# A change to a kernel

A Trainium2 kernel in Tile for eight cores. Each change is traced through the code before it is run; then its result is given, and at the end why.

## The inputs

From the reference program:

~~~python
kernel_name = 'mk_cond_seq_d2_seqx_r2_c563f6'
~~~

The reference program's inputs, by name, type and shape, before any split over the cores:

~~~text
x: bfloat16 [8, 512, 512]
cond_2048: bfloat16 [8, 1024]
mask_BxSx1_fk1: bfloat16 [8, 512, 1]
mask_BxS_ff1: bfloat16 [8, 512]
L0_cond_ln_w: bfloat16 [512]
L0_cond_ln_b: bfloat16 [512]
L0_cond_Wq: bfloat16 [512, 512]
L0_cond_bq: bfloat16 [512]
L0_cond_Wk: bfloat16 [512, 512]
L0_cond_bk: bfloat16 [512]
L0_cond_Wv: bfloat16 [512, 512]
L0_cond_bv: bfloat16 [512]
L0_cond_W_emb: bfloat16 [1024, 1024]
L0_cond_b_emb: bfloat16 [1024]
L0_cond_ln2_w: bfloat16 [512]
L0_cond_ln2_b: bfloat16 [512]
L0_cond_W_out: bfloat16 [512, 512]
L0_cond_b_out: bfloat16 [512]
L1_cond_norm_w: bfloat16 [512]
L1_cond_norm_b: bfloat16 [512]
L1_cond_q_w: bfloat16 [512, 512]
L1_cond_q_b: bfloat16 [512]
L1_cond_k_w: bfloat16 [512, 512]
L1_cond_k_b: bfloat16 [512]
L1_cond_v_w: bfloat16 [512, 512]
L1_cond_v_b: bfloat16 [512]
L1_cond_emb_w: bfloat16 [1024, 1024]
L1_cond_emb_b: bfloat16 [1024]
L1_cond_sb_norm_w: bfloat16 [512]
L1_cond_sb_norm_b: bfloat16 [512]
L1_cond_out_w: bfloat16 [512, 512]
L1_cond_out_b: bfloat16 [512]
~~~

## The kernel

This version passes the check below. Parts that the changes do not touch are left out, as marked.

~~~python
from concourse import bass, mybir
from concourse.libnrt import PhysicalAddress, get_dma_mask_from_physical, logical_to_physical_core_id
BF = mybir.dt.bfloat16
F32 = mybir.dt.float32
ALU = mybir.AluOpType
ACTF = mybir.ActivationFunctionType
AX = mybir.AxisListType
P = 128
T = 512
D = 512
NT = 4
EPS = 1e-5
def input_shard_spec():
    b = ("core_a", "core_b", "hbm")
    return {
        "x": (b, None, None),
        "cond_2048": (b, None),
        "mask_BxSx1_fk1": (b, None, None),
        "mask_BxS_ff1": (b, None),
    }
SAFE_LO, SAFE_HI = 1e-30, 1e30
SAFE_SCORE2 = 3600.0
def kernel(tc, ins, outs):
    nc = tc.nc
    out = outs[0]
    V, S, G, PE = nc.vector, nc.scalar, nc.gpsimd, nc.tensor
    branch_engines = [mybir.EngineType.PE, mybir.EngineType.DVE, mybir.EngineType.Activation]
    import contextlib
    with contextlib.ExitStack() as ctx:
        cst = ctx.enter_context(tc.sbuf_pool(name="cst", bufs=1))
# ... lines 31 to 33 left out
        fbk = ctx.enter_context(tc.sbuf_pool(name="fbk", bufs=1))
        psA = ctx.enter_context(tc.psum_pool(name="psA", bufs=2))
        psB = ctx.enter_context(tc.psum_pool(name="psB", bufs=4))
        def bank(dt=F32):
            if dt == F32:
                return psB.tile([P, 512], F32, name="bk", tag="bk")
            return psB.tile([P, 1024], BF, name="bkh", tag="bk")
        x_sb = act.tile([P, NT, D], BF, name="x_sb")
# ... lines 42 to 45 left out
        def load_rows(rows, names, eng, pos):
            p0 = 0
            for name in names:
# ... lines 49 to 56 left out
                p0 += r
            return p0
        rowsA = cst.tile([16, P], BF, name="rowsA")
        rowsB = cst.tile([64, P], BF, name="rowsB")
        NA = load_rows(rowsA, ["L0_cond_ln_w", "L0_cond_ln_b", "mask_BxSx1_fk1", "L0_cond_bq"], nc.scalar, 0)
        def load_w(name, eng, pieces=2, tag=None):
            w = wp.tile([P, 4, D], BF, name="w_" + name, tag=tag or name)
            src = ins[name].rearrange("(c p) d -> p c d", p=P)
            step = 4 // pieces
            for i in range(pieces):
                eng.dma_start(out=w[:, i * step:(i + 1) * step, :], in_=src[:, i * step:(i + 1) * step, :])
            return w
        def load_bc(ap, name, eng):
            t_ = cst.tile([P, D], BF, name=name)
            eng.dma_start(out=t_[:], in_=ap.to_broadcast([P, D]))
            return t_
        wk0 = load_w("L0_cond_Wk", nc.sync)
        m0bc = load_bc(ins["mask_BxSx1_fk1"].rearrange("o s q -> o (s q)"), "m0bc", nc.sync)
        wv0 = load_w("L0_cond_Wv", nc.sync, 1)
        bv0 = load_bc(ins["L0_cond_bv"].rearrange("(o d) -> o d", o=1), "bv0", nc.sync)
        wq0 = load_w("L0_cond_Wq", nc.sync, 1)
        bo0 = load_bc(ins["L0_cond_b_out"].rearrange("(o d) -> o d", o=1), "bo0", nc.sync)
        m1bc = load_bc(ins["mask_BxS_ff1"][:, :], "m1bc", nc.sync)
        bv1 = load_bc(ins["L1_cond_v_b"].rearrange("(o d) -> o d", o=1), "bv1", nc.sync)
        NB = load_rows(rowsB, ["mask_BxS_ff1", "cond_2048", "L0_cond_ln2_w", "L0_cond_ln2_b", "L0_cond_b_emb",
                               "L1_cond_norm_w", "L1_cond_norm_b", "L1_cond_q_b", "L1_cond_k_b",
                               "L1_cond_sb_norm_w", "L1_cond_sb_norm_b", "L1_cond_emb_b"], nc.sync, NA)
        def load_emb(name, eng):
            w = wp.tile([P, 8, 2 * D], BF, name="we_" + name)
            src = ins[name].rearrange("(c p) d -> p c d", p=P)
            for i in range(4):
                eng.dma_start(out=w[:, 2 * i:2 * i + 2, :], in_=src[:, 2 * i:2 * i + 2, :])
            return w
        we0 = load_emb("L0_cond_W_emb", nc.sync)
        wo0 = load_w("L0_cond_W_out", nc.sync, 1)
        bq0r = cst.tile([1, D], BF, name="bq0r")
        nc.sync.dma_start(out=bq0r[:], in_=ins["L0_cond_bq"].rearrange("(o d) -> o d", o=1))
        wv1 = load_w("L1_cond_v_w", nc.sync, 1)
        wq1 = load_w("L1_cond_q_w", nc.sync, 1)
        wk1 = load_w("L1_cond_k_w", nc.sync, 1)
        bo1 = load_bc(ins["L1_cond_out_b"].rearrange("(o d) -> o d", o=1), "bo1", nc.sync)
        we1 = load_emb("L1_cond_emb_w", nc.sync)
        wo1 = load_w("L1_cond_out_w", nc.sync, 1, "L0_cond_Wk")
        region1 = tc.manual_schedule(engines={mybir.EngineType.PE, mybir.EngineType.Activation, mybir.EngineType.DVE,
                                              mybir.EngineType.Pool})
        ctx1 = contextlib.ExitStack()
        ctx1.enter_context(region1)
        warm = cst.tile([P, D], BF, name="warm")
        V.memset(warm[:], 0.0)
        mhalf = cst.tile([P, NT], F32, name="mhalf")
        V.memset(mhalf[:], -0.5)
        ones1 = cst.tile([1, P], BF, name="ones1")
        V.memset(ones1[:], 1.0)
        onesc = cst.tile([P, 1], BF, name="onesc")
        V.memset(onesc[:], 1.0)
        mean = cst.tile([P, P], BF, name="mean")
        V.memset(mean[:], 1.0 / P)
        tiny = cst.tile([P, 1], F32, name="tiny")
        S.activation(out=tiny[:], in_=mhalf[:, 0:1], func=ACTF.Exp)
        ident = cst.tile([P, P], BF, name="ident")
        G.memset(ident[:], 1.0)
        G.affine_select(out=ident[:], in_=ident[:], compare_op=ALU.is_equal, fill=0.0, base=0,
                        pattern=[[-1, P]], channel_multiplier=1)
        pair = cst.tile([P, 2], BF, name="pair")
# ... lines 121 to 123 left out
        heads = cst.tile([P, 4], BF, name="heads")
# ... lines 125 to 127 left out
        att_bd = cst.tile([P, 4, P], BF, name="att_bd")
        V.memset(att_bd[:], 0.0)
        def keep_busy(n):
            wps = bank()
            for i in range(n):
                PE.matmul(wps[:], lhsT=warm[:, :P], rhs=warm[:], start=True, stop=True)
        keep_busy(13)
        colA = cst.tile([P, NA], F32, name="colA")
        colB = cst.tile([P, NB], F32, name="colB")
        def columns(rows, n, col):
            colp = bank(BF)
            PE.transpose(colp[:, :n], rows[:n, :], ident[:n, :n])
            S.activation(out=col[:], in_=colp[:, :n], func=ACTF.Copy)
        def cvs(name):
            a, r = where[name]
            return colA[:, a:a + r] if a < NA else colB[:, a - NA:a - NA + r]
        def cv(name, c):
            return cvs(name)[:, c:c + 1]
        class Norm:
            def __init__(self, src, z, tag, zsrc=None, chunks=1):
                self.src, self.z, self.tag, self.chunks = src, z, tag, chunks
                self.zsrc = src if zsrc is None else zsrc
                self.st = rot.tile([P, chunks, 6], F32, name="stt", tag="stt" + tag)
                join(self)
            def moments(self):
                for k in range(self.chunks):
                    self.chunk(k)
            def chunk(self, k):
                w = D // self.chunks
                V.bn_stats(out=self.st[:, k, :], in_=self.src[:, k * w:(k + 1) * w])
            def gathered(self):
                V.bn_aggr(out=self.mv, in_=self.st[:])
            def apply(self):
                V.tensor_scalar(out=self.z, in0=self.zsrc, scalar1=self.mv[:, 0:1], scalar2=self.rs, op0=ALU.subtract, op1=ALU.mult)
        def join(*norms):
            n, tag = len(norms), norms[0].tag
            mv = rot.tile([P, n, 2], F32, name="mv", tag="mv%d" % n + tag)
            rs = rot.tile([P, n], F32, name="rs", tag="rs%d" % n + tag)
            for i, n_ in enumerate(norms):
                n_.all_mv, n_.all_rs = mv, rs
                n_.mv, n_.rs = mv[:, i, :], rs[:, i:i + 1]
        def rstd(norm):
            V.tensor_scalar(out=norm.all_rs[:], in0=norm.all_mv[:, :, 1], scalar1=EPS, scalar2=None, op0=ALU.add)
            G.tensor_tensor(out=norm.all_rs[:], in0=norm.all_rs[:], in1=mhalf[:, :norm.all_rs.shape[1]], op=ALU.pow)
        def stats(*norms):
            join(*norms)
            for f in (Norm.moments, Norm.gathered):
                for n_ in norms:
                    f(n_)
            rstd(norms[0])
        def turned(z, tiles):
            wd = P * len(tiles)
            tps = [bank(BF), bank(BF)]
            for i, t in enumerate(tiles):
                for c in range(4):
                    o = (c % 2) * wd + i * P
                    PE.transpose(tps[c // 2][:, o:o + P], z[:, t, c * P:(c + 1) * P], ident[:])
            return tps
        def transposed(z, w, b, dst, tiles, only_dve=False):
            wd = P * len(tiles)
            n0 = tiles[0] * P
            tps = turned(z, tiles)
            for c in (0, 2, 1, 3):
                src = tps[c // 2][:, (c % 2) * wd:(c % 2 + 1) * wd]
                d = dst[:, c, n0:n0 + wd]
                if c < 2 or only_dve:
                    V.tensor_scalar(out=d, in0=src, scalar1=w(c), scalar2=b(c), op0=ALU.mult, op1=ALU.add)
                else:
                    S.activation(out=d, in_=src, func=ACTF.Identity, scale=w(c), bias=b(c))
        def mask_weight(mbc, name, tag):
            mm = cst.tile([P, 1], F32, name="mm" + tag)
            V.tensor_reduce(out=mm[:], in_=mbc[:], axis=AX.X, op=ALU.max)
            em = cst.tile([P, NT], F32, name="em" + tag)
            V.tensor_scalar(out=em[:], in0=cvs(name), scalar1=mm[:], scalar2=1e6, op0=ALU.subtract, op1=ALU.mult)
            emb = cst.tile([P, NT], BF, name="embb" + tag)
            S.activation(out=emb[:], in_=em[:], func=ACTF.Exp)
            emv = cst.tile([P, NT], F32, name="emv" + tag)
            V.tensor_tensor(out=emv[:], in0=emb[:], in1=cvs(name), op=ALU.mult)
            return mm, emb, emv
        def value_bias(bv, emv, tag):
            bvm = act.tile([P, NT, D], BF, name="bvm" + tag, tag="bvm" + tag)
            for t in range(NT):
                G.tensor_tensor(out=bvm[:, t, :], in0=bv[:], in1=emv[:, t:t + 1].to_broadcast([P, D]), op=ALU.mult)
            return bvm
        def all_true(good, n, total, tag):
            rows = good.shape[0]
            fp = bank()
            PE.matmul(fp[0:1, :n], lhsT=onesc[:rows, :], rhs=good, start=True, stop=True)
            cnt = cst.tile([1, 1], F32, name="cnt" + tag)
            V.tensor_reduce(out=cnt[:], in_=fp[0:1, :n], axis=AX.X, op=ALU.add)
            flag = cst.tile([1, 1], mybir.dt.int32, name="flag" + tag)
            V.tensor_scalar(out=flag[:], in0=cnt[:], scalar1=total - 0.5, scalar2=None, op0=ALU.is_lt)
            return flag
        def unsafe(flag, label, engines=branch_engines):
            return tc.If(nc.values_load(flag[0:1, 0:1], engines=engines, min_val=0, max_val=1), label=label, preferred_fallthrough_block=False)
        def with_bias(src, bo, tag):
            xb = act.tile([P, NT - 1, D], BF, name="xb" + tag, tag="xb")
            for t in range(NT - 1):
                G.tensor_tensor(out=xb[:, t, :], in0=src[:, t, :], in1=bo[:], op=ALU.add)
            return xb
        z0 = act.tile([P, NT, D], BF, name="z0", tag="z")
        xnT = act.tile([P, 4, T], BF, name="xnT", tag="xnT")
        ek = act.tile([P, NT, D], BF, name="ek", tag="e1")
        vv = act.tile([P, NT, D], BF, name="vv", tag="e3")
        eqT = act.tile([P, 4, T], BF, name="eqT", tag="e2")
        sums = cst.tile([P, 36], F32, name="sums")
        rec = cst.tile([P, 36], F32, name="rec")
        y0 = act.tile([P, NT, D], BF, name="y0", tag="e4")
        lnw, lnb = (lambda c: cv("L0_cond_ln_w", c)), (lambda c: cv("L0_cond_ln_b", c))
        def key(t):
            kp = bank()
            for c in range(4):
                PE.matmul(kp[:], lhsT=xnT[:, c, t * P:(t + 1) * P], rhs=wk0[:, c, :], start=(c == 0), stop=(c == 3))
            S.activation(out=ek[:, t, :], in_=kp[:], func=ACTF.Exp)
        def query(j):
            qp = bank()
            for c in range(4):
                PE.matmul(qp[:], lhsT=wq0[:, c, j * P:(j + 1) * P], rhs=xnT[:, c, :], start=(c == 0), stop=(c == 3))
            S.activation(out=eqT[:, j, :], in_=qp[:], func=ACTF.Exp, bias=cv("L0_cond_bq", j))
        def value0(t):
            vp = bank()
            for c in range(4):
                PE.matmul(vp[:], lhsT=xnT[:, c, t * P:(t + 1) * P], rhs=wv0[:, c, :], start=(c == 0), stop=(c == 3))
            V.scalar_tensor_tensor(out=vv[:, t, :], in0=vp[:], scalar=emv0[:, t:t + 1], in1=bvm0[:, t, :], op0=ALU.mult, op1=ALU.add)
        n0 = [Norm(x_sb[:, t, :], z0[:, t, :], "a%d" % t) for t in range(NT)]
# ... lines 253 to 284 left out
        V.tensor_copy(out=sums[:, 0:4], in_=sp[:, 0:4])
        V.reciprocal(out=rec[:, 0:4], in_=sums[:, 0:4])
# ... lines 287 to 292 left out
        sig = cst.tile([P, 8], F32, name="sig")
        S.activation(out=sig[:], in_=cvs("cond_2048"), func=ACTF.Tanh, scale=0.5)
        V.tensor_scalar(out=sig[:], in0=sig[:], scalar1=1.0, scalar2=0.5, op0=ALU.add, op1=ALU.mult)
        silb = cst.tile([P, 8], BF, name="silb")
        V.tensor_tensor(out=silb[:], in0=sig[:], in1=cvs("cond_2048"), op=ALU.mult)
        query(1)
        def mix_k():
            ap_ = bank()
            for j in range(4):
                for t in range(NT):
                    PE.matmul(ap_[:, j * P:(j + 1) * P], lhsT=ek[:, t, j * P:(j + 1) * P], rhs=vv[:, t, j * P:(j + 1) * P],
                              start=(t == 0), stop=(t == 3))
            ap3 = ap_[:].rearrange("p (j l) -> p j l", j=4)
            for hh in range(2):
                sl = slice(64 * hh, 64 * hh + 64)
                V.tensor_tensor(out=att_bd[sl, :, sl], in0=ap3[sl, :, sl],
                                in1=rec[sl, 0:4].unsqueeze(2).to_broadcast([64, 4, 64]), op=ALU.mult)
        def mixed(t):
            yp = bank()
            for j in range(4):
                PE.matmul(yp[:, j * P:(j + 1) * P], lhsT=eqT[:, j, t * P:(t + 1) * P], rhs=att_bd[:, j, :], start=True, stop=True)
            V.tensor_tensor(out=y0[:, t, :].rearrange("p (h d) -> p h d", h=8), in0=yp[:].rearrange("p (h d) -> p h d", h=8),
                            in1=rec[:, 4 + 8 * t:12 + 8 * t].unsqueeze(2).to_broadcast([P, 8, 64]), op=ALU.mult)
        mix_k()
        query(2)
        query(3)
        va = act.tile([P, NT, 16, 33], BF, name="va")
        for t in range(NT):
            G.tensor_copy(out=va[:, t, :, 32:33], in_=em1[:, t:t + 1].unsqueeze(2).to_broadcast([P, 16, 1]))
        keep_busy(2)
        sq_ = bank()
        for j in range(4):
            for t in range(NT):
                o = t * 8 + 2 * j
                PE.matmul(sq_[:, o:o + 2], lhsT=eqT[:, j, t * P:(t + 1) * P], rhs=pair[:], start=True, stop=True)
        V.tensor_copy(out=sums[:, 4:36], in_=sq_[:, 0:32])
        good = cst.tile([P, 36], BF, name="good")
        low = cst.tile([P, 36], BF, name="low")
        V.reciprocal(out=rec[:, 4:36], in_=sums[:, 4:36])
        V.tensor_scalar(out=low[:], in0=sums[:], scalar1=SAFE_LO, scalar2=None, op0=ALU.is_gt)
        V.scalar_tensor_tensor(out=good[:], in0=sums[:], scalar=SAFE_HI, in1=low[:], op0=ALU.is_lt, op1=ALU.mult)
        mixed(0)
        flag0 = all_true(good[:], 36, 36.0 * P, "0")
        mixed(1)
        def condition(we, be, tag):
            ep = bank()
            for j in range(8):
                for c in range(8):
                    PE.matmul(ep[:, j:j + 1], lhsT=we[:, c, j * P:(j + 1) * P], rhs=silb[:, c:c + 1], start=(c == 0), stop=(c == 7))
            e = cst.tile([P, 8], F32, name="e" + tag)
            return ep, e, be
        def style_begin(out, t, res, bo, cols):
            PE.matmul(out, lhsT=mean[:], rhs=bo[:, cols], start=True, stop=False)
            PE.matmul(out, lhsT=ident[:], rhs=res[:, t, cols], start=False, stop=False)
        opa = psA.tile([P, 1024], F32, name="opa", tag="st")
        opb = psA.tile([P, 1024], F32, name="opb", tag="st")
        halves = [slice(0, 512), slice(512, 1024)]
        op0 = [(opa, opb)[t // 2][:, halves[t % 2]] for t in range(NT)]
        for t in range(NT):
            style_begin(op0[t], t, x_sb, bo0, slice(0, D))
        with unsafe(flag0, "l0"):
            mb = fbk.tile([1, T], F32, name="mb", tag="f_s")
            V.tensor_scalar(out=mb[:], in0=m0bc[0:1, :], scalar1=mm0[0:1, :], scalar2=1e6, op0=ALU.subtract, op1=ALU.mult)
            mbhi = fbk.tile([1, T], BF, name="mbhi", tag="f_p")
            V.tensor_copy(out=mbhi[:], in_=mb[:])
            mblo = fbk.tile([1, T], BF, name="mblo", tag="f_lo")
            V.tensor_tensor(out=mblo[:], in0=mb[:], in1=mbhi[:], op=ALU.subtract)
            fmax = fbk.tile([P, 8], F32, name="fmax", tag="f_max")
            for j in range(4):
                kp = bank()
                for c in range(4):
                    PE.matmul(kp[:], lhsT=wk0[:, c, j * P:(j + 1) * P], rhs=xnT[:, c, :], start=(c == 0), stop=False)
                PE.matmul(kp[:], lhsT=ones1[:], rhs=mbhi[:], start=False, stop=False)
                PE.matmul(kp[:], lhsT=ones1[:], rhs=mblo[:], start=False, stop=True)
                V.tensor_reduce(out=fmax[:, j:j + 1], in_=kp[:], axis=AX.X, op=ALU.max, negate=True)
                fe = fbk.tile([P, T], BF, name="fe", tag="f_e")
                S.activation(out=fe[:], in_=kp[:], func=ACTF.Exp, bias=fmax[:, j:j + 1], accum_out=sums[:, j:j + 1])
                tp = bank(BF)
                for t in range(NT):
                    PE.transpose(tp[:, t * P:(t + 1) * P], fe[:, t * P:(t + 1) * P], ident[:])
                V.tensor_copy(out=ek[:, :, j * P:(j + 1) * P], in_=tp[:, :512].rearrange("p (t d) -> p t d", t=4))
            for t in range(NT):
                qp = bank()
                for c in range(4):
                    PE.matmul(qp[:], lhsT=xnT[:, c, t * P:(t + 1) * P], rhs=wq0[:, c, :], start=(c == 0), stop=False)
                PE.matmul(qp[:], lhsT=ones1[:], rhs=bq0r[:], start=False, stop=True)
                q3 = qp[:].rearrange("p (h d) -> p h d", h=8)
                fm = fbk.tile([P, 8], F32, name="fm", tag="f_max")
                V.tensor_reduce(out=fm[:], in_=q3, axis=AX.X, op=ALU.max)
                fq = fbk.tile([P, D], F32, name="fq", tag="f_q")
                V.tensor_tensor(out=fq[:].rearrange("p (h d) -> p h d", h=8), in0=q3,
                                in1=fm[:].unsqueeze(2).to_broadcast([P, 8, 64]), op=ALU.subtract)
                fe = fbk.tile([P, D], BF, name="feq", tag="f_e")
                S.activation(out=fe[:], in_=fq[:], func=ACTF.Exp)
                V.tensor_reduce(out=sums[:, 4 + 8 * t:12 + 8 * t], in_=fe[:].rearrange("p (h d) -> p h d", h=8), axis=AX.X, op=ALU.add)
                tp = bank(BF)
                for j in range(4):
                    PE.transpose(tp[:, j * P:(j + 1) * P], fe[:, j * P:(j + 1) * P], ident[:])
                V.tensor_copy(out=eqT[:, :, t * P:(t + 1) * P], in_=tp[:, :512].rearrange("p (j n) -> p j n", j=4))
                vp = bank()
                for c in range(4):
                    PE.matmul(vp[:], lhsT=xnT[:, c, t * P:(t + 1) * P], rhs=wv0[:, c, :], start=(c == 0), stop=(c == 3))
# ... lines 395 to 400 left out
        def conditioned(ep_e, lw, lb, tag):
            ep, e, be = ep_e
            V.tensor_tensor(out=e[:], in0=ep[:, :8], in1=cvs(be), op=ALU.add)
            A = cst.tile([P, 4], F32, name="A" + tag)
            B = cst.tile([P, 4], F32, name="B" + tag)
            V.scalar_tensor_tensor(out=A[:], in0=e[:, 0:4], scalar=1.0, in1=cvs(lw), op0=ALU.add, op1=ALU.mult)
            V.scalar_tensor_tensor(out=B[:], in0=e[:, 0:4], scalar=1.0, in1=cvs(lb), op0=ALU.add, op1=ALU.mult)
            V.tensor_tensor(out=B[:], in0=B[:], in1=e[:, 4:8], op=ALU.add)
            return A, B
        class Stylize:
            def __init__(self, y, z, tiles, A, B, wo, res, dst, tag, halves=False):
                self.__dict__.update(y=y, z=z, tiles=tiles, A=A, B=B, wo=wo, res=res, dst=dst, tag=tag, halves=halves)
                self.w = len(tiles) * P
            def stats(self):
                self.nm = [Norm(self.y[:, t, :], self.z[:, t, :], self.tag + str(i)) for i, t in enumerate(self.tiles)]
                stats(*self.nm)
            def apply(self):
                for n_ in self.nm:
                    n_.apply()
            def turn(self):
                w, A, B = self.w, self.A, self.B
                self.sT = rot.tile([P, 4, w], BF, name="sT", tag="sT")
                tps = turned(self.z, self.tiles)
                tp = [tps[c // 2][:, (c % 2) * w:(c % 2 + 1) * w] for c in range(4)]
                if not self.halves:
                    for c in range(4):
                        S.activation(out=self.sT[:, c, :], in_=tp[c], func=ACTF.Silu, scale=A[:, c:c + 1], bias=B[:, c:c + 1])
                    return
                self.u = rot.tile([P, 4, w], BF, name="u", tag="u")
                for c in range(4):
                    V.tensor_scalar(out=self.u[:, c, :], in0=tp[c], scalar1=A[:, c:c + 1], scalar2=B[:, c:c + 1], op0=ALU.mult, op1=ALU.add)
            def gate(self):
                th = rot.tile([P, 4, self.w], BF, name="th", tag="th", bufs=1)
                S.activation(out=th[:], in_=self.u[:], func=ACTF.Tanh)
                V.scalar_tensor_tensor(out=self.sT[:], in0=th[:], scalar=1.0, in1=self.u[:], op0=ALU.add, op1=ALU.mult)
            def project(self, i, half):
                t = self.tiles[i]
                if half == 0:
                    self.op = bank()
                for c in (2 * half, 2 * half + 1):
                    PE.matmul(self.op[:], lhsT=self.sT[:, c, i * P:(i + 1) * P], rhs=self.wo[:, c, :], start=(c == 0), stop=(c == 3))
                if half == 1:
                    V.tensor_tensor(out=self.dst(t), in0=self.op[:], in1=self.res(t), op=ALU.add)
            def finish(self, out, i, cols):
                for c in range(4):
                    PE.matmul(out, lhsT=self.sT[:, c, i * P:(i + 1) * P], rhs=self.wo[:, c, cols], start=False, stop=(c == 3))
        parts = {}
        def value(t, half):
            if half == 0:
                parts["v"] = bank()
            vp = parts["v"]
            for c in (2 * half, 2 * half + 1):
                PE.matmul(vp[:], lhsT=xnT1[:, c, t * P:(t + 1) * P], rhs=wv1[:, c, :], start=(c == 0), stop=(c == 3))
            if half == 1:
                V.scalar_tensor_tensor(out=va[:, t, :, 0:32], in0=vp[:].rearrange("p (h d) -> p h d", h=16), scalar=emv1[:, t:t + 1],
                                       in1=bvm1[:, t, :].rearrange("p (h d) -> p h d", h=16), op0=ALU.mult, op1=ALU.add)
        nrm = cst.tile([P, 3], BF, name="nrm")
        sqq = act.tile([P, 4, T], BF, name="sqq", tag="e1")
        sqk = act.tile([P, 4, T], BF, name="sqk", tag="e3")
        half_a, half_b, whole = slice(0, 256), slice(256, 512), slice(0, 512)
        def project_q(j, r, act=False):
            pp = bank()
            w = r.stop - r.start
            for c in range(4):
                PE.matmul(pp[:, :w], lhsT=wq1[:, c, j * P:(j + 1) * P], rhs=xnT1[:, c, r], start=(c == 0), stop=(c == 3))
            if act:
                S.activation(out=qT[:, j, r], in_=pp[:, :w], func=ACTF.Identity, bias=cv("L1_cond_q_b", j))
            else:
                V.tensor_scalar(out=qT[:, j, r], in0=pp[:, :w], scalar1=cv("L1_cond_q_b", j), scalar2=None, op0=ALU.add)
            G.tensor_tensor(out=sqq[:, j, r], in0=qT[:, j, r], in1=qT[:, j, r], op=ALU.mult)
        def project_k(j, r, act=False, cs=(0, 1, 2, 3)):
            if cs[0] == 0:
                parts["k"] = bank()
            pp = parts["k"]
            w = r.stop - r.start
            for c in cs:
                PE.matmul(pp[:, :w], lhsT=wk1[:, c, j * P:(j + 1) * P], rhs=xnT1[:, c, r], start=(c == 0), stop=(c == 3))
            if cs[-1] < 3:
                return
            if act:
                S.activation(out=kT[:, j, r], in_=pp[:, :w], func=ACTF.Identity, bias=cv("L1_cond_k_b", j))
            else:
                V.tensor_scalar(out=kT[:, j, r], in0=pp[:, :w], scalar1=cv("L1_cond_k_b", j), scalar2=None, op0=ALU.add)
            G.tensor_tensor(out=sqk[:, j, r], in0=kT[:, j, r], in1=kT[:, j, r], op=ALU.mult)
        def norms(i):
            np_ = bank()
            ts = (range(NT), range(2), range(2, NT))[i]
            n = 0
            for j in range(4):
                for t in ts:
                    PE.matmul(np_[:, n:n + 4], lhsT=(sqk, sqq, sqq)[i][:, j, t * P:(t + 1) * P], rhs=heads[:], start=True, stop=True)
                    n += 4
            V.tensor_reduce(out=nrm[:, i:i + 1], in_=np_[:, :n], axis=AX.X, op=ALU.max)
        def bound_rows(i):
            bp = bank()
            for o, c in enumerate((0, i)):
                PE.matmul(bp[0:1, o * P:(o + 1) * P], lhsT=nrm[:, c:c + 1], rhs=ident[:], start=True, stop=True)
            nm = cst.tile([1, 2], F32, name="nm%d" % i)
            V.tensor_reduce(out=nm[:], in_=bp[0:1, :2 * P].rearrange("o (i p) -> o i p", i=2), axis=AX.X, op=ALU.max)
            ok = cst.tile([1, 1], F32, name="ok%d" % i)
            V.tensor_scalar(out=ok[:], in0=nm[:, 0:1], scalar1=nm[:, 1:2], scalar2=SAFE_SCORE2, op0=ALU.mult, op1=ALU.is_lt)
            flag = cst.tile([1, 1], mybir.dt.int32, name="flag1%d" % i)
            V.tensor_scalar(out=flag[:], in0=ok[:], scalar1=0.5, scalar2=None, op0=ALU.is_lt)
            flag1.append(flag)
        x1 = act.tile([P, NT, D], BF, name="x1")
        z1 = act.tile([P, NT, D], BF, name="z1", tag="z")
        z2 = act.tile([P, NT, D], BF, name="z2", tag="z2")
        xnT1 = act.tile([P, 4, T], BF, name="xnT1", tag="xnT")
        kT = act.tile([P, 4, T], BF, name="kT", tag="e2")
        qT = act.tile([P, 4, T], BF, name="qT")
        Ah1 = cst.tile([P, 4], F32, name="Ah1")
        Bh1 = cst.tile([P, 4], F32, name="Bh1")
        full1 = []
        def style_weights(e1):
            A1, B1 = conditioned(e1, "L1_cond_sb_norm_w", "L1_cond_sb_norm_b", "1")
            V.tensor_scalar(out=Ah1[:], in0=A1[:], scalar1=0.5, scalar2=None, op0=ALU.mult)
            V.tensor_scalar(out=Bh1[:], in0=B1[:], scalar1=0.5, scalar2=None, op0=ALU.mult)
            full1.extend((A1, B1))
        n1 = [Norm(y0[:, t, :], z1[:, t, :], "b%d" % t) for t in range(NT)]
        sa = Stylize(y0, z1, [0, 1], None, None, wo0, None, None, "b")
        sb = Stylize(y0, z1, [2, 3], None, None, wo0, None, None, "b")
        full = slice(0, D)
        n2 = [Norm(op0[t], z2[:, t, :], "c%d" % t, zsrc=None if t < 2 else x1[:, t, :]) for t in range(NT)]
        S.activation(out=tiny[:], in_=rec[:, 0:1], func=ACTF.Silu)
        stats(n1[0], n1[1])
        mixed(2)
        n1[0].apply()
        n1[1].apply()
        e0 = condition(we0, "L0_cond_b_emb", "0")
        A0, B0 = conditioned(e0, "L0_cond_ln2_w", "L0_cond_ln2_b", "0")
        sa.A = sb.A = A0
        sa.B = sb.B = B0
        mixed(3)
        keep_busy(1)
        sa.turn()
        keep_busy(4)
        stats(n1[2], n1[3])
        n1[2].apply()
        n1[3].apply()
        sa.finish(op0[0], 0, full)
        sa.finish(op0[1], 1, full)
        sb.turn()
        e1 = condition(we1, "L1_cond_emb_b", "1")
        stats(n2[0], n2[1])
        S.activation(out=tiny[:], in_=sb.sT[:, 3, 0:1], func=ACTF.Exp)
        n2[0].apply()
        n2[1].apply()
        style_weights(e1)
        for t in (0, 1):
            S.activation(out=x1[:, t, :], in_=op0[t], func=ACTF.Copy)
        sb.finish(op0[2], 0, full)
        sb.finish(op0[3], 1, full)
        lnw1, lnb1 = (lambda c: cv("L1_cond_norm_w", c)), (lambda c: cv("L1_cond_norm_b", c))
        transposed(z2, lnw1, lnb1, xnT1, [0, 1])
        stats(n2[2], n2[3])
        project_k(0, half_a, True)
        project_q(0, half_a, True)
        for t in (2, 3):
            S.activation(out=x1[:, t, :], in_=op0[t], func=ACTF.Copy)
        project_k(1, half_a, True)
        project_q(1, half_a)
        n2[2].apply()
        n2[3].apply()
        ctx1.close()
        y1 = act.tile([P, NT, D], BF, name="y1", tag="z2")
        z3 = act.tile([P, NT, D], BF, name="z3", tag="z")
        o_sb = act.tile([P, NT, D], BF, name="o_sb", tag="e4")
        recv = act.tile([P, 7, NT, D], BF, name="recv")
        def attention_true_max(tiles):
            mb = fbk.tile([P, T], F32, name="mb1", tag="f_q")
            V.tensor_scalar(out=mb[:], in0=m1bc[:], scalar1=mm1[:], scalar2=1e6, op0=ALU.subtract, op1=ALU.mult)
            fv = act.tile([P, NT, D], BF, name="fv", tag="e3")
            mcol = cvs("mask_BxS_ff1")
            xt = xnT1[:].rearrange("p c (t n) -> p c t n", t=NT)
            hf = fbk.tile([P, 4], F32, name="hf", tag="f_h")
            V.tensor_copy(out=hf[:], in_=heads[:])
            def one(ap):
                return ap.rearrange("p o n -> p (o n)")
            with tc.For_i(0, NT, 1) as t:
                vp = bank()
                for c in range(4):
                    PE.matmul(vp[:], lhsT=one(xt[:, c, bass.ds(t, 1), :]), rhs=wv1[:, c, :], start=(c == 0), stop=(c == 3))
                V.tensor_tensor(out=vp[:], in0=vp[:], in1=bv1[:], op=ALU.add)
                V.tensor_scalar(out=one(fv[:, bass.ds(t, 1), :]), in0=vp[:], scalar1=mcol[:, bass.ds(t, 1)], scalar2=None, op0=ALU.mult)
            with tc.For_i(0, 4, 1) as g:
                kg = one(kT[:, bass.ds(g, 1), :])
                with tc.For_i(0, 4, 1) as h:
                    for t in tiles:
                        sp_ = bank()
                        qg = fbk.tile([P, P], BF, name="qg", tag="f_g")
                        V.tensor_scalar(out=qg[:], in0=one(qT[:, bass.ds(g, 1), t * P:(t + 1) * P]), scalar1=hf[:, bass.ds(h, 1)],
                                        scalar2=None, op0=ALU.mult)
                        PE.matmul(sp_[:], lhsT=qg[:], rhs=kg, start=True, stop=True)
                        fs = fbk.tile([P, T], F32, name="fs", tag="f_s")
                        V.tensor_tensor(out=fs[:], in0=sp_[:], in1=mb[:], op=ALU.add)
                        fm = fbk.tile([P, 2], F32, name="fm1", tag="f_max")
                        V.tensor_reduce(out=fm[:, 0:1], in_=fs[:], axis=AX.X, op=ALU.max, negate=True)
                        fe = fbk.tile([P, T], BF, name="fe1", tag="f_e")
                        S.activation(out=fe[:], in_=fs[:], func=ACTF.Exp, bias=fm[:, 0:1], accum_out=fm[:, 1:2])
                        tp = bank(BF)
                        for m in range(NT):
                            PE.transpose(tp[:, m * P:(m + 1) * P], fe[:, m * P:(m + 1) * P], ident[:])
                        fp = fbk.tile([P, T], BF, name="fp1", tag="f_p")
                        V.tensor_copy(out=fp[:], in_=tp[:, :512])
                        yp = bank()
                        def heads_of(ap):
                            ap = ap.rearrange("p (g h d) -> p g h d", g=4, h=4)[:, bass.ds(g, 1), bass.ds(h, 1), :]
                            return ap.rearrange("p o u d -> p (o u d)")
                        for m in range(NT):
                            PE.matmul(yp[:, 0:32], lhsT=fp[:, m * P:(m + 1) * P], rhs=heads_of(fv[:, m, :]), start=(m == 0), stop=(m == 3))
                        V.reciprocal(out=fm[:, 0:1], in_=fm[:, 1:2])
                        V.tensor_scalar(out=heads_of(y1[:, t, :]), in0=yp[:, 0:32], scalar1=fm[:, 0:1], scalar2=None, op0=ALU.mult)
        od = out.rearrange("b (t p) d -> p b t d", p=P)
        blocks = [[0, 1], [2], [3]]
        last = len(blocks) - 1
        nlast = Norm(y1[:, 3, :], z3[:, 3, :], "e", chunks=4)
        class Group:
            def __init__(self, bi, g):
                self.bi, self.g, self.tiles = bi, g, blocks[bi]
                self.n = len(self.tiles)
                self.pt = None
            def alloc(self):
                if self.pt is None:
                    self.pt = rot.tile([P, 4, 4, self.n * P], BF, name="pt", tag="pt", bufs=3)
            def values(self, h):
                if h == 0:
                    if (self.bi, self.g) == (last, 3):
                        hold = psA.tile([P, 1024], F32, name="hold", tag="st")
                        self.yp = hold[:, :132].rearrange("p (i h d) -> p i h d", i=1, h=4)
                    else:
                        self.yp = psB.tile([P, self.n, 4, 33], F32, name="yp", tag="bk")
                for i in range(self.n):
                    for m in range(4):
                        mm = PE.matmul(self.yp[:, i, h, :], lhsT=self.pt[:, h, m, i * P:(i + 1) * P], rhs=va[:, m, self.g * 4 + h, :],
                                  start=(m == 0), stop=(m == 3))
                if h == 3 and (self.bi, self.g) != (last, 3):
                    self.normalize()
            def normalize(self):
                    rc = rot.tile([P, self.n, 4, 1], F32, name="rc", tag="rc")
                    V.reciprocal(out=rc[:], in_=self.yp[:, :, :, 32:33])
                    for i, t in enumerate(self.tiles):
                        V.tensor_tensor(out=y1[:, t, self.g * P:(self.g + 1) * P].rearrange("p (h d) -> p h d", h=4), in0=self.yp[:, i, :, 0:32],
                                        in1=rc[:, i, :, :].to_broadcast([P, 4, 32]), op=ALU.mult)
                    if self.bi == last:
                        nlast.chunk(self.g)
        class Step:
            def __init__(self, grp, k):
                self.grp = grp
                self.h = 2 * (k % 2)
                w = 4 // grp.n
                self.ms = range(k // 2 * w, (k // 2 + 1) * w)
            def scores(self):
                g, n = self.grp.g, self.grp.n
                n0, w = self.grp.tiles[0] * P, n * P
                self.st = psA.tile([P, 1024], F32, name="st", tag="st")
                for i, m in enumerate(self.ms):
                    for h in (self.h, self.h + 1):
                        hr = slice(32 * h, 32 * h + 32)
                        o = 512 * (h - self.h) + i * w
                        PE.matmul(self.st[:, o:o + w], lhsT=kT[hr, g, m * P:(m + 1) * P], rhs=qT[hr, g, n0:n0 + w], start=True, stop=True)
            def exp(self):
                self.grp.alloc()
                S.activation(out=self.grp.pt[:, self.h:self.h + 2, self.ms[0]:self.ms[-1] + 1, :].rearrange("p h m n -> p h (m n)"),
                             in_=self.st[:].rearrange("p (h c) -> p h c", h=2), func=ACTF.Exp)
        groups = [[Group(bi, g) for g in range(4)] for bi in range(len(blocks))]
        order = [(0, g, k) for ks in ((0, 1), (2, 3)) for g in (0, 1) for k in ks]
        for bi in range(len(blocks)):
            for g in range(4):
                order += [(bi, g, k) for k in range(2 * len(blocks[bi])) if (bi, g, k) not in order]
        steps = [Step(groups[bi][g], k) for bi, g, k in order]
        done_at = {(bi, g): i for i, (bi, g, k) in enumerate(order)}
        NS = len(steps)
        fill = {k: [] for k in range(NS + 8)}
        flag1, xb1 = [], []
        def at(k, f, *args):
            fill[k].append((f, args))
        def values_all(grp):
            for h in range(4):
                grp.values(h)
        def branch(bi):
            with unsafe(flag1[min(bi, 1)], "l1_%d" % bi, mybir.ALL_ENGINES):
                attention_true_max(blocks[bi])
                if bi == last:
                    for k in range(3):
                        nlast.chunk(k)
                    gl = groups[last][3]
                    V.tensor_copy(out=gl.yp[:, 0, :, 0:32], in_=y1[:, 3, 3 * P:4 * P].rearrange("p (h d) -> p h d", h=4))
                    V.memset(gl.yp[:, 0, :, 32:33], 1.0)
        sty = [Stylize(y1, z3, tiles, full1[0] if bi == last else Ah1, full1[1] if bi == last else Bh1, wo1,
                       lambda t: xb1[0][:, t, :], lambda t: o_sb[:, t, :], "d%d" % bi, halves=bi < last)
               for bi, tiles in enumerate(blocks)]
        with tc.collective(replica_groups=[list(range(8))], shared_outs=[recv[:]], sems=len(blocks) + 1) as cc:
            def gather(bi):
                tiles = blocks[bi]
                sl = slice(tiles[0], tiles[-1] + 1)
                split = bi == last
                def slot(mask):
                    return bi + 1 if split and mask != 0xffff else bi
                for arm in tc.SwitchCoreId([mybir.EngineType.Pool, mybir.EngineType.SP]):
                    rank = arm.logical % 8
                    root = logical_to_physical_core_id(arm.logical - rank, arm.node_id_4, trn_type="TRN2")
                    if rank == 0:
# ... lines 703 to 707 left out
                        for k in (bi, bi + 1):
# ... lines 709 to 719 left out
                            for a, b in runs:
                                for t in tiles:
                                    nc.sync.dma_start(out=od[:, a:b, t, :], in_=recv[:, a - 1:b - 1, t, :])
                    else:
                        pa = PhysicalAddress.from_phys(root)
                        mask = get_dma_mask_from_physical(arm.pa.phys, root)
                        cc.remote_dma(recv[:, rank - 1, sl, :], o_sb[:, sl, :], remote_sem=cc.sems[slot(mask)], pid=pa.pnc,
                                      routing_id=pa.rid, dma_engine_mask=mask)
            lo, hi = (0, 1), (2, 3)
            at(0, lambda: transposed(z2, lnw1, lnb1, xnT1, [2, 3], True))
            at(0, value, 0, 0)
            at(1, value, 0, 1)
# ... lines 732 to 753 left out
            for gs in groups:
                for grp in gs:
                    k = done_at[(grp.bi, grp.g)]
                    for h in range(4):
                        if grp.n == 2 and grp.g < 2:
                            at((9, 10 + h // 2)[grp.g], grp.values, h)
                        elif grp.n == 2 and grp.g == 2:
                            at(12 + h // 2, grp.values, h)
                        else:
                            at(k - 1 + h // 2, grp.values, h)
            for bi in range(last):
                k = done_at[(bi, 3)] + 1
                fill[k][:0] = [(branch, (bi,)), (sty[bi].stats, ())]
                d = len(blocks[bi]) - 1
                at(k + 1 + d, sty[bi].apply)
                at(k + 2 + d, sty[bi].turn)
                at(k + 4 + d, sty[bi].gate)
                for i in range(len(blocks[bi])):
                    at(k + 5 + d + 2 * i, sty[bi].project, i, 0)
                    at(k + 6 + d + 2 * i, sty[bi].project, i, 1)
                at(k + 6 + 3 * d, gather, bi)
            for k in (13, 15, 17, 19, 20, 21, 26, 27, 28):
                at(k, keep_busy, 1)
            with tc.manual_schedule(engines={mybir.EngineType.PE, mybir.EngineType.Activation, mybir.EngineType.DVE, mybir.EngineType.Pool}):
                steps[0].scores()
                steps[1].scores()
                for k in range(NS):
                    steps[k].exp()
                    if k + 2 < NS:
                        steps[k + 2].scores()
                    for f, args in fill[k]:
                        f(*args)
# ... lines 786 to 788 left out
                opl = psA.tile([P, 1024], F32, name="opl", tag="st")
                ops = [opl[:, 0:512], opl[:, 512:1024]]
                cols = [slice(0, 256), slice(256, 512)]
                for k in range(2):
                    style_begin(ops[k][:, :256], 3, x1, bo1, cols[k])
                branch(last)
                groups[last][3].normalize()
                S.activation(out=tiny[:], in_=groups[last][3].pt[:, 3, 3, 0:1], func=ACTF.Silu)
                nlast.gathered()
                rstd(nlast)
                nlast.apply()
                keep_busy(9)
                sty[last].turn()
                for k in range(2):
                    sty[last].finish(ops[k][:, :256], 0, cols[k])
                V.tensor_copy(out=o_sb[:, 3, cols[0]], in_=ops[0][:, :256])
                S.activation(out=o_sb[:, 3, cols[1]], in_=ops[1][:, :256], func=ACTF.Copy)
                gather(last)
~~~

## The check

Each version is built for the chip and then run in the instruction-level simulator with its race detector on. The run must end, and the outputs must be finite and agree with the reference within bounds. A version can fail by a data race, a semaphore race, a deadlock, NaN or inf, wrong values, a read of memory that it has not written, or a refusal by the build. The simulator fills memory that was never written with NaN and refuses most reads of bytes that still belong to an earlier tile. Tile gives a tile its slot at its first write; tiles of one tag take their slots in the order in which the code first writes them, while other ready work may be reordered; a deadlock over slots is found when the kernel is built.

## Change 1, to the kernel above

~~~diff
--- before.py
+++ after.py
@@ -91,11 +91,11 @@
         wo0 = load_w("L0_cond_W_out", nc.sync, 1)
         bq0r = cst.tile([1, D], BF, name="bq0r")
         nc.sync.dma_start(out=bq0r[:], in_=ins["L0_cond_bq"].rearrange("(o d) -> o d", o=1))
-        wv1 = load_w("L1_cond_v_w", nc.sync, 1)
+        we1 = load_emb("L1_cond_emb_w", nc.sync)
         wq1 = load_w("L1_cond_q_w", nc.sync, 1)
         wk1 = load_w("L1_cond_k_w", nc.sync, 1)
+        wv1 = load_w("L1_cond_v_w", nc.sync, 1)
         bo1 = load_bc(ins["L1_cond_out_b"].rearrange("(o d) -> o d", o=1), "bo1", nc.sync)
-        we1 = load_emb("L1_cond_emb_w", nc.sync)
         wo1 = load_w("L1_cond_out_w", nc.sync, 1, "L0_cond_Wk")
         region1 = tc.manual_schedule(engines={mybir.EngineType.PE, mybir.EngineType.Activation, mybir.EngineType.DVE,
                                               mybir.EngineType.Pool})
@@ -334,11 +334,13 @@
         mixed(0)
         flag0 = all_true(good[:], 36, 36.0 * P, "0")
         mixed(1)
+        def condition_half(we, ep, js):
+            for j in js:
+                for c in range(8):
+                    PE.matmul(ep[:, j:j + 1], lhsT=we[:, c, j * P:(j + 1) * P], rhs=silb[:, c:c + 1], start=(c == 0), stop=(c == 7))
         def condition(we, be, tag):
             ep = bank()
-            for j in range(8):
-                for c in range(8):
-                    PE.matmul(ep[:, j:j + 1], lhsT=we[:, c, j * P:(j + 1) * P], rhs=silb[:, c:c + 1], start=(c == 0), stop=(c == 7))
+            condition_half(we, ep, range(8))
             e = cst.tile([P, 8], F32, name="e" + tag)
             return ep, e, be
         def style_begin(out, t, res, bo, cols):
@@ -355,7 +357,7 @@
             V.tensor_scalar(out=mb[:], in0=m0bc[0:1, :], scalar1=mm0[0:1, :], scalar2=1e6, op0=ALU.subtract, op1=ALU.mult)
             mbhi = fbk.tile([1, T], BF, name="mbhi", tag="f_p")
             V.tensor_copy(out=mbhi[:], in_=mb[:])
-            mblo = fbk.tile([1, T], BF, name="mblo", tag="f_lo")
+            mblo = fbk.tile([1, T], BF, name="mblo", tag="f_q")
             V.tensor_tensor(out=mblo[:], in0=mb[:], in1=mbhi[:], op=ALU.subtract)
             fmax = fbk.tile([P, 8], F32, name="fmax", tag="f_max")
             for j in range(4):
@@ -467,6 +469,10 @@
                 S.activation(out=qT[:, j, r], in_=pp[:, :w], func=ACTF.Identity, bias=cv("L1_cond_q_b", j))
             else:
                 V.tensor_scalar(out=qT[:, j, r], in0=pp[:, :w], scalar1=cv("L1_cond_q_b", j), scalar2=None, op0=ALU.add)
+            if r.start:
+                for h in range(4):
+                    hr = slice(32 * h, 32 * h + 32)
+                    V.tensor_copy(out=qM[hr, j, h, :], in_=qT[hr, j, r])
             G.tensor_tensor(out=sqq[:, j, r], in0=qT[:, j, r], in1=qT[:, j, r], op=ALU.mult)
         def project_k(j, r, act=False, cs=(0, 1, 2, 3)):
             if cs[0] == 0:
@@ -507,6 +513,9 @@
         z2 = act.tile([P, NT, D], BF, name="z2", tag="z2")
         xnT1 = act.tile([P, 4, T], BF, name="xnT1", tag="xnT")
         kT = act.tile([P, 4, T], BF, name="kT", tag="e2")
+        qM = act.tile([P, 4, 4, 256], BF, name="qM")
+        for j in range(4):
+            G.memset(qM[:, j, :, :], 0.0)
         qT = act.tile([P, 4, T], BF, name="qT")
         Ah1 = cst.tile([P, 4], F32, name="Ah1")
         Bh1 = cst.tile([P, 4], F32, name="Bh1")
@@ -540,19 +549,21 @@
         sa.finish(op0[0], 0, full)
         sa.finish(op0[1], 1, full)
         sb.turn()
-        e1 = condition(we1, "L1_cond_emb_b", "1")
+        e1 = bank(), cst.tile([P, 8], F32, name="e1"), "L1_cond_emb_b"
+        condition_half(we1, e1[0], range(3))
         stats(n2[0], n2[1])
         S.activation(out=tiny[:], in_=sb.sT[:, 3, 0:1], func=ACTF.Exp)
         n2[0].apply()
         n2[1].apply()
-        style_weights(e1)
         for t in (0, 1):
             S.activation(out=x1[:, t, :], in_=op0[t], func=ACTF.Copy)
         sb.finish(op0[2], 0, full)
         sb.finish(op0[3], 1, full)
         lnw1, lnb1 = (lambda c: cv("L1_cond_norm_w", c)), (lambda c: cv("L1_cond_norm_b", c))
         transposed(z2, lnw1, lnb1, xnT1, [0, 1])
+        condition_half(we1, e1[0], range(3, 8))
         stats(n2[2], n2[3])
+        style_weights(e1)
         project_k(0, half_a, True)
         project_q(0, half_a, True)
         for t in (2, 3):
@@ -622,6 +633,8 @@
             def alloc(self):
                 if self.pt is None:
                     self.pt = rot.tile([P, 4, 4, self.n * P], BF, name="pt", tag="pt", bufs=3)
+            def weights(self, m, h, i):
+                return self.pt[:, h, m, i * P:(i + 1) * P] if self.n == 2 else self.pt[:, m, h, :]
             def values(self, h):
                 if h == 0:
                     if (self.bi, self.g) == (last, 3):
@@ -631,7 +644,7 @@
                         self.yp = psB.tile([P, self.n, 4, 33], F32, name="yp", tag="bk")
                 for i in range(self.n):
                     for m in range(4):
-                        mm = PE.matmul(self.yp[:, i, h, :], lhsT=self.pt[:, h, m, i * P:(i + 1) * P], rhs=va[:, m, self.g * 4 + h, :],
+                        mm = PE.matmul(self.yp[:, i, h, :], lhsT=self.weights(m, h, i), rhs=va[:, m, self.g * 4 + h, :],
                                   start=(m == 0), stop=(m == 3))
                 if h == 3 and (self.bi, self.g) != (last, 3):
                     self.normalize()
@@ -645,23 +658,34 @@
                         nlast.chunk(self.g)
         class Step:
             def __init__(self, grp, k):
-                self.grp = grp
-                self.h = 2 * (k % 2)
-                w = 4 // grp.n
-                self.ms = range(k // 2 * w, (k // 2 + 1) * w)
+                self.grp, self.k = grp, k
             def scores(self):
-                g, n = self.grp.g, self.grp.n
-                n0, w = self.grp.tiles[0] * P, n * P
+                g = self.grp.g
                 self.st = psA.tile([P, 1024], F32, name="st", tag="st")
-                for i, m in enumerate(self.ms):
-                    for h in (self.h, self.h + 1):
-                        hr = slice(32 * h, 32 * h + 32)
-                        o = 512 * (h - self.h) + i * w
-                        PE.matmul(self.st[:, o:o + w], lhsT=kT[hr, g, m * P:(m + 1) * P], rhs=qT[hr, g, n0:n0 + w], start=True, stop=True)
+                if self.grp.n == 2:
+                    for i in range(2):
+                        m = self.k // 2 * 2 + i
+                        for o in range(2):
+                            h = 2 * (self.k % 2) + o
+                            hr = slice(32 * h, 32 * h + 32)
+                            PE.matmul(self.st[:, 512 * o + 256 * i:512 * o + 256 * i + 256], lhsT=kT[hr, g, m * P:(m + 1) * P],
+                                      rhs=qT[hr, g, 0:256], start=True, stop=True)
+                else:
+                    n0 = self.grp.tiles[0] * P - 256
+                    for i in range(2):
+                        m = 2 * self.k + i
+                        PE.matmul(self.st[:, 512 * i:512 * i + 512].rearrange("p (h n) -> p h n", h=4), lhsT=kT[:, g, m * P:(m + 1) * P],
+                                  rhs=qM[:, g, :, n0:n0 + P], start=True, stop=True)
             def exp(self):
                 self.grp.alloc()
-                S.activation(out=self.grp.pt[:, self.h:self.h + 2, self.ms[0]:self.ms[-1] + 1, :].rearrange("p h m n -> p h (m n)"),
-                             in_=self.st[:].rearrange("p (h c) -> p h c", h=2), func=ACTF.Exp)
+                if self.grp.n == 2:
+                    h, m = 2 * (self.k % 2), self.k // 2 * 2
+                    out_ = self.grp.pt[:, h:h + 2, m:m + 2, :].rearrange("p h m n -> p h (m n)")
+                    in__ = self.st[:].rearrange("p (h c) -> p h c", h=2)
+                else:
+                    out_ = self.grp.pt[:, 2 * self.k:2 * self.k + 2, :, :].rearrange("p m h n -> p (m h n)")
+                    in__ = self.st[:]
+                S.activation(out=out_, in_=in__, func=ACTF.Exp)
         groups = [[Group(bi, g) for g in range(4)] for bi in range(len(blocks))]
         order = [(0, g, k) for ks in ((0, 1), (2, 3)) for g in (0, 1) for k in ks]
         for bi in range(len(blocks)):
@@ -760,9 +784,9 @@
                         elif grp.n == 2 and grp.g == 2:
                             at(12 + h // 2, grp.values, h)
                         else:
-                            at(k - 1 + h // 2, grp.values, h)
+                            at(k - (1 if grp.n == 2 else 0) + h // 2, grp.values, h)
             for bi in range(last):
-                k = done_at[(bi, 3)] + 1
+                k = done_at[(bi, 3)] + (1 if len(blocks[bi]) == 2 else 2)
                 fill[k][:0] = [(branch, (bi,)), (sty[bi].stats, ())]
                 d = len(blocks[bi]) - 1
                 at(k + 1 + d, sty[bi].apply)
@@ -772,8 +796,6 @@
                     at(k + 5 + d + 2 * i, sty[bi].project, i, 0)
                     at(k + 6 + d + 2 * i, sty[bi].project, i, 1)
                 at(k + 6 + 3 * d, gather, bi)
-            for k in (13, 15, 17, 19, 20, 21, 26, 27, 28):
-                at(k, keep_busy, 1)
             with tc.manual_schedule(engines={mybir.EngineType.PE, mybir.EngineType.Activation, mybir.EngineType.DVE, mybir.EngineType.Pool}):
                 steps[0].scores()
                 steps[1].scores()
~~~

### Trace

1. The diff in order, without judgement.
 - Loads: `we1` moves before `wq1`, `wv1` after `wk1`, all on the sync queue.
 - `condition_half(we, ep, js)` is split from `condition`.
 - `mblo` moves from tag `f_lo` to `f_q`.
 - `project_q` copies four 32-partition strips of `qT` into `qM` if `r.start` is nonzero.
 - `qM` [P,4,4,256] bf16 is allocated and zeroed by Pool.
 - `e1` is filled in two parts; `style_weights` moves later.
 - `weights`, `Step.scores` and `Step.exp` get a single-tile form over `qM`, with `pt` as [m, h, n].
 - Value calls of single-tile groups and the branch of block 1 move one step later.
 - Nine `keep_busy` calls go.

2. Load order. Each moved load writes its own tile. `wo1`, the one load that takes over a slot (`L0_cond_Wk`), stays last, so no moved load queues behind its wait on `wk0`. Closed.

3. Does `mblo` on `f_q` collide with `fq`? `mblo` is last read in the j loop, by `rhs=mblo[:]`; `fq` is first written in the following t loop. The release precedes the next write in code order, and `fq` (2048 bytes) already sets the slot size. The matmuls that release it wait on nothing of `fq`. Closed.

4. The `e1` bank. `condition_half(we1, e1[0], range(3))` writes columns 0 to 2, each group closed at c == 7. The second call writes 3 to 7. Each `start=True` clears written-bits of the bank but not data, as the Trainium skill's PSUM page states, and no group is open across another. The bank stays live over `transposed`, which takes two more: three of psB's four. `conditioned` reads `ep[:, :8]` in `style_weights`, emitted after all eight columns and before `project_k` asks for a bank. The tuple order matches `ep, e, be = ep_e`. `full1`, `Ah1` and `Bh1` are filled before `sty` is built. Closed.

5. Who writes `qM`? Pool memsets `qM[:, j, :, :]` for j 0 to 3, covering every byte. Then `V.tensor_copy(out=qM[hr, j, h, :], in_=qT[hr, j, r])` fills partitions 32h to 32h+31. With r = `half_b`, both sides are [32, 256] and start on the same partition; one SBUF input, legal on VectorE. Tile orders the memset before the copy and the copy before the matmul.
 The calls for `half_b` lie in left-out lines. A call with `whole` would have r.start 0 and skip the copy. The separate `norms(1)` over tiles 0,1 and `norms(2)` over 2,3 agree with q projected by halves, but the calls themselves are unseen.

6. Single-tile scores. Block 1: `n0` = 256 - 256 = 0; block 2: 128. For k = 0, m = 0, 1; for k = 1, m = 2, 3. The moving operand `qM[:, g, :, n0:n0 + P]` is [128, 4, 128], 512 columns; the output is one 2 KiB bank. Contraction runs over 128 partitions, but strip h of `qM` is nonzero only in partitions 32h to 32h+31, so column h*128+n is head h's score. Correct.
 For pairs, o = 0, 1 selects different banks, so the two row tiles of a pair do not share a bank, which the PSUM page forbids at one time.

7. Exp and reading. `st` column 512i + 128h + n goes to `pt[:, 2k+i, h, n]` through `"p m h n -> p (m h n)"`; 1024 elements on both sides. `weights` reads `pt[:, m, h, :]`. For pairs the old [h, m] order is kept on both sides. Consistent.

8. Step order. NS = 16 + 8 + 8 = 32. Single groups finish at 17, 19, 21, 23 and 25, 27, 29, 31. All four m blocks now exist only after the second exp. `at(k - 0 + h // 2)` puts heads 0, 1 at k, after `steps[k].exp()`, and heads 2, 3 at k+1. Group (1,3) normalizes at 24; `branch(1)` stands first at 25. Good. Group (2,3) uses 31 and 32, so fill[32] must be drained; that would be in the left-out lines 786 to 788, where three lines are hidden, and `fill` has NS + 8 entries. Nothing printed contradicts a drain.

9. psA slots. After st30 and st31, `hold` is first written in fill[31], taking st30's slot after exp 30; `opl` follows in st31's slot after exp 31. `hold` stays live to `normalize`. No cycle. For `pt` with three buffers, group (1,0) at 16 replaces (0,1), whose values end at 11; (2,0) at 24 replaces (1,1), ended at 20. Closed.

10. Does a psB tile now live over `branch(1)`? sty[0] projects tile 1 at 24 (half 0) and 25 (half 1); `branch(1)` is prepended to 25. So `self.op` is open across the If, which it was not before. Inside, `vp`, then `sp_`, `tp` and `yp`, fit in the other three slots, since slots come from a free pool and each is released inside. The If has no write to sty[0]'s `sT`. An open accumulation keeps its bank to itself. Closed on the printed lines.

11. Gathers. sty[0]: project at 25, then gather at 25, in append order. sty[1], k = 25: apply 26, turn 27, gate 29, project 30 and 31, then gather at 31. `th` with one buffer is used at 21 and 29. The order of gathers 0, 1, 2 is unchanged; the body of `gather` is partly left out.

12. Removed `keep_busy`: its banks were never read. Closed.

13. Space. `qM` adds 4*4*256*2 = 8192 bytes per partition; `f_lo` gives back 1024; net 7168. Visible large tiles: weights 61440, act about 93312 with `qM`, `pt` 24576, the remainder near 30 KiB with default buffer counts in left-out lines. That lands near the 208 KiB limit, but the exact total cannot be formed.

14. Weighing. No printed line gives a race, a cycle or a wrong index. The riskiest new access is the masked `rhs=qM[:, g, :, n0:n0 + P]`, closed by the full memset plus the strip copy. What remains is the SBUF total and the unseen q calls and fill drain. The forecast is a pass, with a build refusal for space the next most likely.

Verdict before the run: it passes the check (chance of passing: 77 in 100).

### Result

The version deadlocked.

~~~text
concourse.bass_interp.DeadlockException: Deadlock detected!
Tile bk_1822 (needed by I-1804, BassTileConditionalBlock from kernel.py::705) is waiting for a slot of tag 'bk' (without tag= or offset=, a tile's tag is its name) of pool 'psB' (bufs=4); only 1 of that tag's slots is held (by bk_1783), but this control-flow block can't start until as many are free as its body uses.
If the tiles on a line above must be live at the same time, raise bufs= for their tag or give some of them another tag.
Core 0, ins I-1882, InstBNStats from kernel.py::157 deadlocked waiting for instruction I-1876, InstTensorScalarPtr from kernel.py::623 to complete in instruction I-1882
Core 0, ins I-1882, InstBNStats from kernel.py::157 deadlocked waiting for instruction I-1804, BassTileConditionalBlock from kernel.py::705 to start in instruction I-1882
Core 0, ins I-1883, InstBNStatsAggregate from kernel.py::159 deadlocked waiting for instruction I-1882, InstBNStats from kernel.py::157 to complete in instruction I-1883
Core 0, ins I-1884, InstTensorScalarPtr from kernel.py::170 deadlocked waiting for instruction I-1883, InstBNStatsAggregate from kernel.py::159 to complete in instruction I-1884
Core 0, ins I-1885, InstTensorTensor from kernel.py::171 deadlocked waiting for instruction I-1884, InstTensorScalarPtr from kernel.py::170 to complete in instruction I-1885
Core 0, ins I-1885, InstTensorTensor from kernel.py::171 deadlocked waiting for instruction I-1804, BassTileConditionalBlock from kernel.py::705 to start in instruction I-1885
Core 0, ins I-1887, InstMatmult from kernel.py::647 deadlocked waiting for instruction I-1804, BassTileConditionalBlock from kernel.py::705 to start in instruction I-1887
Core 0, ins I-1887, InstMatmult from kernel.py::647 deadlocked waiting for instruction I-1823, InstMatmult from kernel.py::593 to start in instruction I-1887
[cut]
~~~

## Trying a fix

The message says that a block from line 705, the `tc.If` of `branch`, cannot start: `bk_1783` holds one of psB's four `bk` slots. The body's `vp`, `sp_`, `tp` and `yp` take all four. One `InstBNStats` follows it, so it is `branch(1)`; the message is cut. For block 0, k = 16 and d = 1: tile 1 gets half 0 at 24 and half 1 at 25, so `self.op` is open between them. The changed `(1 if len(blocks[bi]) == 2 else 2)` moved `branch(1)` from the front of 24 to the front of 25. With the body and psB's `bufs=4` as they are, a repair must leave no `bk` bank open there. Returning `branch(1)` to 24 would put it before group (1,3)'s last values, so half 0 moves instead, to half 1's step. Other printed branches have no open `bk` tile.

~~~diff
--- before.py
+++ after.py
@@ -794,5 +794,5 @@
                 at(k + 4 + d, sty[bi].gate)
                 for i in range(len(blocks[bi])):
-                    at(k + 5 + d + 2 * i, sty[bi].project, i, 0)
+                    at(k + 6 + d + 2 * i, sty[bi].project, i, 0)
                     at(k + 6 + d + 2 * i, sty[bi].project, i, 1)
                 at(k + 6 + 3 * d, gather, bi)
~~~

Both halves of a tile now run in one step, at 23 and 25 for block 0 and 31 for block 1, half 0 appended first and the gather after them. `branch(1)` stands at the front of 25, so it finds four free slots. The bank and space totals do not grow. What remains is the drain of `fill[32]`, likely in the left-out lines, and the unseen `half_b` calls; both are minor beside the closed fault. Chance of passing: 87 in 100.

The patched version passed the check.

The run confirms that `branch(1)` starts once no projection bank spans it, and that the left-out lines hide no second fault of this check; the patched version was not run on a chip. It cures the fault and keeps the change. It gives up the spread of a tile's two halves over two steps. Tile 0 and block 1, which needed no cure, lose it too; moving both halves of tile 1 and the gather one step later would also close it.

## Why change 1 failed

The deciding rule is in the message: a control-flow block "can't start until as many are free as its body uses". They must be free all at once, before its first instruction. The open bank is freed only after the half-1 matmuls and the add that reads it, and the code places these behind the block, inside `tc.manual_schedule` for their engines; the message shows a later matmul and the `InstBNStats` waiting for the block to start. So each waits for the other. Before the change `branch(1)` stood ahead of the `bank()` call of tile 1, half 0.

On a chip. The build stops while the instructions are being ordered, so no program exists and nothing reaches a chip.

The trace in hindsight. Step 10 went wrong. It found the right place and even noted that `self.op` is "open across the If, which it was not before". It then closed with "`vp`, then `sp_`, `tp` and `yp`, fit in the other three slots, since slots come from a free pool and each is released inside". That assumed that a conditional needs its slots only one by one while the body runs. Four tiles were named against three free slots, and the reuse was taken for granted. The Tile behaviour that an If is scheduled as one discrete unit pointed the other way.

The step indices in steps 8 and 11, recounted, hold: 23 for `done_at[(1, 3)]`, and half 1 of tile 1 and the gather of `sty[0]` in 25. Step 14 dropped the finding: its "No printed line gives a race, a cycle or a wrong index" is false, since the printed step indices, `bufs=4` and the body's four `bank()` tiles give the cycle. It ranked space as the next most likely failure; the patched version, which takes no less space, was built and passed.

To carry over. When a change moves a Tile If to another step, list every tile of the tags its body uses that is opened before it and whose last use is held behind it, by a dependence or, as here, by the fixed order of the engines. Those tiles plus all the further slots the body uses must fit in `bufs`, because by the message the block waits until as many are free before it starts.
